# A change to a kernel

A Trainium2 kernel in raw Bass. Each change is traced through the code before it is run; then its result is given, and at the end why.

## The inputs

From the reference program:

~~~python
kernel_name = 'mk_gnn_resnorm_d2_gnn_r8_74b7f2'
~~~

The reference program's inputs, by name, type and shape:

~~~text
x: float32 [12500, 128]
src: int32 [400000]
dst: int32 [400000]
edge_attr_64: float32 [400000, 64]
L0_gnn_W1: float32 [128, 192]
L0_gnn_b1: float32 [128]
L0_gnn_W2: float32 [128, 128]
L0_gnn_b2: float32 [128]
L0_gnn_Wih: float32 [384, 128]
L0_gnn_bih: float32 [384]
L0_gnn_Whh: float32 [384, 128]
L0_gnn_bhh: float32 [384]
L1_gnn_weight: float32 [128, 128]
L1_gnn_root_weight: float32 [128, 128]
L1_gnn_bias: float32 [128]
~~~

## The kernel

This version passes the check below. Parts that the changes do not touch are left out, as marked.

~~~python
from contextlib import ExitStack
import concourse.bass as bass
from concourse import mybir
fp32 = mybir.dt.float32
fp16 = mybir.dt.float16
int32 = mybir.dt.int32
ALU = mybir.AluOpType
ACT = mybir.ActivationFunctionType
AX = mybir.AxisListType
NODES, EDGES, D, DE = 12500, 400000, 128, 64
P = 128
TILES = EDGES // P
BT = 5
BLOCKS = TILES // BT
BE = BT * P
SEGW = 32
GN = 4
# ... lines 18 to 21 left out
NP = CH * LO
GP = NP // GN
W = NP // P
GR = P // GN
# ... lines 26 to 36 left out
WB = 7
# ... lines 38 to 48 left out
C, LOS = 49, 256
RW = 2 * C
NG = NP // 2
GB = 10
PAIRS = GB // 2
PH = 32
PT = 5
PN = PT * P
OPEN = 36
ITER = 18
TAIL = BLOCKS - OPEN - ITER * PH
ACC = 1792
# ... lines 61 to 63 left out
TS = NP // P
XC = 2 * D + 1
RING = 7
# ... lines 67 to 72 left out
class Place:
# ... lines 74 to 78 left out
    def ps(self, name, cols=512):
        return self.ctx.enter_context(self.nc.psum_tensor(self.prefix + name, [P, cols], fp32))
    def sem(self, name):
        sem = self.ctx.enter_context(self.nc.semaphore(self.prefix + name))
        Place.taken.append(sem.num)
        return sem
# ... lines 85 to 88 left out
def reach(eng, sem, value):
    if not isinstance(value, int) or value > 0:
        eng.wait_ge(sem, value)
class Step:
# ... lines 93 to 96 left out
    def turn(self, ring, n, back=0):
# ... lines 98 to 100 left out
def clear_semaphores(nc):
    with nc.Block() as block:
        @block.gpsimd
        def _(pool):
# ... lines 105 to 108 left out
def tall(ap, m):
    return ap.unsqueeze(1).broadcast_to([ap.shape[0], m, ap.shape[1]])
def prologue(nc, h):
# ... lines 112 to 123 left out
    with ExitStack() as ctx:
# ... lines 125 to 130 left out
        c1, lo = dst4[:].bitcast(fp32), src4[:].bitcast(fp32)
# ... lines 132 to 141 left out
        before, less, prev = m.sb("before", [C, LOS]), m.sb("less", [C, LOS]), m.sb("prev", [C, 1])
# ... lines 143 to 149 left out
        rows, both = m.sb("rows", [P, 1]), m.sb("both", [P, 1])
# ... lines 151 to 176 left out
        made, kept, sums, moved, own_step = m.sem("made"), m.sem("kept"), m.sem("sums"), m.sem("moved"), m.sem("own_step")
# ... lines 178 to 185 left out
        def _(sp):
# ... lines 187 to 218 left out
        def _(act):
# ... lines 220 to 232 left out
            def e_copy(n):
# ... lines 234 to 237 left out
                tiles = pair_tiles(n)
# ... lines 239 to 274 left out
        def _(pool):
# ... lines 276 to 298 left out
            nc.gpsimd.affine_select(out=upper[:], in_=upper[:], compare_op=ALU.is_gt, fill=0.0, base=0,
                                    pattern=[[1, C]], channel_multiplier=-1).then_inc(masks, 1)
# ... lines 301 to 308 left out
            for t in range(GT):
                if t >= 8:
                    pool.wait_ge(wnd_turned, t // 4 - 1)
                    pool.sem_inc(own_step, 1)
# ... lines 313 to 325 left out
        def _(dve):
            V = nc.vector
            def edge_codes():
# ... lines 329 to 331 left out
                V.tensor_single_scalar(src4[:], src4[:], LOS - 1, ALU.bitwise_and).then_inc(lo_int, 1)
                dve.wait_ge(dst_in, 64)
                V.scalar_tensor_tensor(c1, dst4[:], float(C), hi4[:], ALU.mult, ALU.add).then_inc(c1_ready, 1)
# ... lines 335 to 377 left out
            def running_sum():
                dve.wait_ge(halved, 1)
                V.tensor_copy(hist2[:], psm[0:C, 0:LOS]).then_inc(scan, 1)
                dve.wait_ge(masks, 5)
                dve.wait_ge(scan, 2)
                V.tensor_tensor_scan(cum[:], hist2[:], zrow[:], 0.0, ALU.add, ALU.add).then_inc(scan, 1)
                dve.wait_ge(scan, 3)
                V.tensor_tensor(before[:], cum[:], hist2[:], ALU.subtract).then_inc(scan, 1)
            def first_edges():
                dve.wait_ge(prev_ready, 1)
                V.tensor_copy(prev[:], psm[0:C, LOS:LOS + 1]).then_inc(scan, 1)
                dve.wait_ge(scan, 5)
                V.tensor_scalar(less[:], before[:], prev[:, 0:1], -1.0, ALU.add, ALU.add).then_inc(scan, 1)
# ... lines 391 to 395 left out
            def keys(q):
# ... lines 397 to 400 left out
                V.scalar_tensor_tensor(far[:, 0:n], psc[q % 2][:, 0:n], float(-RW * 4 * P * q), iota98[:, 0:n],
                                       ALU.add, ALU.subtract).then_inc(key1_far, 1)
# ... lines 403 to 409 left out
            def verdict():
# ... lines 411 to 416 left out
                V.tensor_reduce(rows[:], deg2[:].rearrange("p t e -> p (t e)"), AX.X, ALU.add).then_inc(picked, 1)
                dve.wait_ge(picked, 1)
                V.tensor_tensor(both[:], rows[:], h.caught[:], ALU.add).then_inc(picked, 1)
                dve.wait_ge(total, 1)
                V.tensor_tensor(okays[:], okays[:], psm[0:1, 448:449], ALU.add).then_inc(told, 1)
                dve.wait_ge(told, 1)
                V.tensor_scalar(right[:], okays[:], float(2 * EDGES + BLOCKS), None, ALU.is_equal).then_inc(told, 1)
                dve.wait_ge(told, 2)
                V.tensor_copy(h.sorted[:], right[:]).then_inc(told, 1)
            def folded_weights():
                dve.wait_ge(given, 80)
                V.tensor_copy(bsum[:, 0:D], bih[:, 0:D]).then_inc(sums, 1)
                V.tensor_tensor(bsum[:, D:3 * D], bih[:, D:3 * D], bhh[:, 0:2 * D], ALU.add).then_inc(sums, 1)
                V.tensor_copy(bsum[:, 3 * D:], bhh[:, 2 * D:]).then_inc(sums, 1)
                dve.wait_ge(made, 2)
                V.tensor_copy(h.wc[:], psy[0][:, 0:3 * D]).then_inc(kept, 1)
# ... lines 433 to 436 left out
                V.tensor_tensor(h.root1[:], h.root[:], h.ident[:], ALU.add).then_inc(kept, 1)
# ... lines 438 to 455 left out
        def _(pe):
# ... lines 457 to 483 left out
            def rows_before():
                pe.wait_ge(scan, 3)
                nc.tensor.matmul(psm[0:C, LOS:LOS + 1], upper[:], cum[:, LOS - 1:LOS], start=True, stop=True).then_inc(prev_ready, 1)
            def turn_first():
                pe.wait_ge(scan, 7)
                nc.tensor.transpose(psm[:, 384:384 + C], first[:], h.ident[0:C, 0:C]).then_inc(turned, 1)
# ... lines 490 to 534 left out
    def __init__(self, i, p, tiles=PT, col=0):
        self.i, self.p, self.tiles, self.col = i, p, tiles, col
    def n(self, per, plus=0):
        return self.i * per + (self.p * per + plus)
# ... lines 539 to 555 left out
def stream(nc, h):
    with ExitStack() as ctx:
        m = Place(nc, ctx, "stream")
        acc = m.sb("acc", [P, ACC])
        sums = m.sb("sums", [P, TS, P + 1])
# ... lines 561 to 569 left out
        deg2 = m.sb("deg2", [2, PN])
        rz, nn = m.sb("rz", [P, PT, 2 * D]), m.sb("nn", [P, PT, D])
        df, vb = m.sb("df", [P, PT, D]), m.sb("vb", [P, PT, D])
        st, mv = m.sb("st", [P, PT, 6]), m.sb("mv", [P, PT, 2])
        var, std, rstd = m.sb("var", [P, PT]), m.sb("std", [P, PT]), m.sb("rstd", [P, PT])
        tt = xb = m.sb("xb", [P, PT, D])
        xtb, rb = m.sb("xtb", [D, PT, P]), m.sb("rb", [P, PT, D])
        z = [m.sb("z0", [P, PT, XC], fp16), m.sb("z1", [P, 3, XC], fp16)]
        strip = [m.sb(f"strip{k}", [P, PT, LOS], fp16) for k in range(RING)]
        late = [col1[k // 3][:, k % 3 * 3:k % 3 * 3 + 3, :] for k in range(6)] + [a_sb[0][:, 0:3, 0:LOS]]
# ... lines 580 to 584 left out
        fstd, frstd, fmid = [[m.sb(f"{x}{k}", [P, 2]) for k in range(2)] for x in ("fstd", "frstd", "fmid")]
        tiny = m.sb("tiny", [P, 1])
# ... lines 587 to 596 stand in the diff
        seg1_ready, agg_done = m.sem("seg1_ready"), m.sem("agg_done")
        twin_ready, hot_ready, a_done, a_out = m.sem("twin_ready"), m.sem("hot_ready"), m.sem("a_done"), m.sem("a_out")
        ea_ready, cleared, rolled = m.sem("ea_ready"), m.sem("cleared"), m.sem("rolled")
        xt_in, deg_in, ones_set = m.sem("xt_in"), m.sem("deg_in"), m.sem("ones_set")
        xq_turned, xq_ready, g_done, rz_ready = m.sem("xq_turned"), m.sem("xq_ready"), m.sem("g_done"), m.sem("rz_ready")
        rh_done, t_ready, n_ready, mix = m.sem("rh_done"), m.sem("t_ready"), m.sem("n_ready"), m.sem("mix")
        v_done, stats, var_ready, std_ready = m.sem("v_done"), m.sem("stats"), m.sem("var_ready"), m.sem("std_ready")
# ... lines 604 to 610 stand in the diff
        out_ready, out_stored = m.sem("out_ready"), m.sems("out_stored", 4)
        block = ctx.enter_context(nc.Block())
        LAST = [Phase(0, ITER), Phase(0, ITER + 1, 3, PN)]
        @block.sync
        def _(sp):
            def load_idx(s, n):
                k = s.c // (PH // 2) % 2
                if s.c >= PH:
                    for x in range(YR):
                        b = s.back(PH // 2 + 1 + x)
                        sp.wait_ge(gathered[b.c % YR], b.turn(YR, 16 * BT))
                sp.dma_start(idx[k][:, 0:n, :], h.src_idx[bass.ds(s.times(1), n)].rearrange("b p t -> p b t")).then_inc(idx_in[k], 16)
            def load_phase(ph):
                n = ph.tiles * P
                sp.wait_ge(g_done, ph.n(PT, 1))
                sp.dma_start(xt[:, 0:n], h.xT[:, bass.ds(ph.n(PN), n)]).then_inc(xt_in, 16)
                sp.dma_start(deg2[0:1, 0:n], h.deg[:, bass.ds(ph.n(PN), n)]).then_inc(deg_in, 16)
            def load_strip(ph, c, to, arrived):
                n, at = ph.tiles * (P // 2), ph.n(PN // 2)
                for e in range(2):
                    sp.dma_start(to[e::2, 0:ph.tiles, :],
                                 h.A[at // AG][e * C + c:e * C + c + 1, at % AG * LOS:(at % AG + n) * LOS].rearrange("a (t g l) -> (a g) t l", g=64, l=LOS)
                                 ).then_inc(arrived, 16)
            def store_r(ph):
                n = ph.tiles * P
                sp.wait_ge(r_ready, ph.n(1, 1))
                sp.dma_start(h.r[bass.ds(ph.n(PN), n), :].rearrange("(t p) f -> p t f", p=P), rb[:, 0:ph.tiles]).then_inc(r_stored, 16)
            def body(s, k=None, ph=None):
                if k == 0:
                    load_phase(ph)
                if s.c % (PH // 2) == 8 and s.c > PH // 2:
                    load_idx(s.back(-8), min(PH // 2, BLOCKS - s.c - 8))
                reach(sp, e_done, s.times(2, -2))
# ... lines 644 to 646 left out
                    for x in range(AR):
                        sp.wait_ge(a_stored[x], 16 * uses(x, PH * (ph.p + 1)))
# ... lines 649 to 663 stand in the diff
            sp.sem_inc(r_stored, 1)
            sp.wait_ge(ones_set, 1)
            sp.wait_ge(h.deg_stored, 16)
            block_loop(sp, body)
            for x in range(AR):
                sp.wait_ge(a_stored[x], 16 * uses(x, BLOCKS))
            def load_late(c):
                load_strip(LAST[1], c, late[c % RING], late_in[c % RING])
            def load_r(c):
                if c >= 2:
                    sp.wait_ge(o_ready, 2 * (c - 1))
                if c == (ITER + 1) * PN // LOS:
                    sp.wait_ge(r_stored, 16 * (ITER + 2) + 1)
                sp.dma_start(rr[c % 2], h.r[c * LOS:(c + 1) * LOS, :].rearrange("(e p) f -> p e f", e=2)).then_inc(r_in[c % 2], 16)
            def store_out(c):
                sp.wait_ge(out_ready, 2 * c + 2)
                sp.dma_start(h.out[c * LOS:(c + 1) * LOS, :].rearrange("(e p) f -> p e f", e=2), out[c % 4]
                             ).then_inc(out_stored[c % 4], 16)
            for c in range(RING - 1):
                load_late(c)
            sp.wait_ge(r_stored, 16 * (ITER + 1) + 1)
            for c in range(2):
                load_r(c)
            store_r(LAST[1])
# ... lines 688 to 694 stand in the diff
                    load_r(c + 2)
                if c >= 3:
                    store_out(c - 3)
            for c in range(C - 3, C):
                store_out(c)
            for x in range(4):
                sp.wait_ge(out_stored[x], 16 * ((C + 3 - x) // 4))
        @block.gpsimd
        def _(pool):
            def body(s, k=None, ph=None):
                if s.c < 4:
                    return
                if s.c % (PH // 2) == 0:
                    pool.wait_ge(idx_in[s.c // (PH // 2) % 2], s.turn(PH, 16))
                reach(pool, relu_done, s.times(1, 1 - YR))
                reach(pool, e_done, s.times(2, -6))
# ... lines 711 to 717 left out
        def _(act):
            def store_a(s):
                act.wait_ge(a_out, s.times(PAIRS, PAIRS))
                at = s.c * GB
                act.dma_start(h.A[at // AG][:, at % AG * LOS:(at % AG + GB) * LOS],
# ... lines 723 to 726 left out
            def gate_work(k, ph):
                T = ph.tiles
                if k == 3:
                    act.wait_ge(xq_turned, ph.n(1, 1))
                    for lo in range(0, T, 4):
                        hi = min(lo + 4, T)
                        last = nc.scalar.copy(xq[:, lo:hi, :], psw[lo // 4][:, 0:(hi - lo) * D].rearrange("p (t d) -> p t d", d=D))
                    last.then_inc(xq_ready, 1)
# ... lines 735 to 741 stand in the diff
                if k == 9:
                    act.wait_ge(var_ready, ph.n(1, 1))
                    nc.scalar.activation(std[:, 0:T], var[:, 0:T], ACT.Sqrt).then_inc(std_ready, 1)
                if k == 10:
# ... lines 746 to 758 stand in the diff
                    act.wait_ge(a_stored[s.c % AR], s.turn(AR, 16, 1))
                for j in range(PAIRS):
                    act.wait_ge(a_done, s.times(PAIRS, j + 1))
                    nc.scalar.copy(a_sb[s.c % AR][0:RW, j, :], psa[BANK[j]][0:RW, :]).then_inc(a_out, 1)
# ... lines 763 to 768 left out
            act.sem_inc(xtb_ready, 1)
            block_loop(act, body)
            store_a(Step(0, BLOCKS - 1))
            for k in range(13):
                gate_work(k, LAST[1])
            act.wait_ge(ones_set, 4)
            def keep_turned(c):
                act.wait_ge(m_turned, c + 1)
                reach(act, prod_done, c - 1)
                nc.scalar.copy(mt[c % 2], turn[c % 2][:, 0:2 * P].rearrange("p (e d) -> p e d", d=P)).then_inc(mt_ready, 1)
# ... lines 779 to 795 left out
            for x in range(AR):
                act.wait_ge(a_stored[x], 16 * uses(x, BLOCKS))
        @block.vector
        def _(dve):
# ... lines 800 to 805 left out
            def add_segment(s, at):
                dve.wait_ge(e_done, s.times(2, 4 if s.c < BLOCKS - 1 else 3))
                reach(dve, agg_done, s.times(1))
                V.tensor_tensor(acc[:, bass.ds(at, SEGW)], acc[:, bass.ds(at, SEGW)], pse[1][:, 2 * D:2 * D + SEGW],
                                ALU.add).then_inc(agg_done, 1)
            def add_gathered(s, half):
                lo, hi = ((0, 3), (3, BT))[half]
                dve.wait_ge(e_done, s.times(2, half + 1))
                if half == 0:
                    dve.wait_ge(gathered[s.c % YR], s.turn(YR, 16 * BT))
                V.tensor_tensor(yg[s.c % YR][:, lo:hi, :], pse[half][:, 0:(hi - lo) * D].rearrange("p (t d) -> p t d", d=D),
                                yg[s.c % YR][:, lo:hi, :], ALU.add).then_inc(sum_done, 1)
            def twins(s):
                w = twin[s.c % 2]
                V.tensor_copy(w[:], h.keys[:, :, bass.ds(s.times(GB), GB)].unsqueeze(3).broadcast_to([P, 2, GB, 2])
                              ).then_inc(twin_ready, 1)
# ... lines 822 to 828 stand in the diff
                V.tensor_tensor(row1[s.c % 2][:].rearrange("p g (a b) -> p g a b", b=2), paired(RW, GB),
                                twin_of(s, 0, 0, GB, RW), ALU.is_equal)
            def cols(s, half):
                lo, hi = ((0, 6), (6, GB))[half]
                V.tensor_tensor(col1[s.c % 2][:, lo:hi, :].rearrange("p g (a b) -> p g a b", b=2), paired(LOS, hi - lo),
                                twin_of(s, 1, lo, hi, LOS), ALU.is_equal).then_inc(hot_ready, 1)
# ... lines 835 to 852 stand in the diff
                    V.tensor_tensor(tt[:, t, :], tt[:, t, :], w[:, 0:D], ALU.add).then_inc(t_ready, 1)
                if k == 9:
# ... lines 855 to 857 left out
                    V.tensor_tensor(df[:, 0:T], df[:, 0:T], rz[:, 0:T, D:], ALU.mult).then_inc(mix, 1)
                    V.tensor_tensor(nn[:, 0:T], nn[:, 0:T], xq[:, 0:T], ALU.add).then_inc(mix, 1)
                    dve.wait_ge(mix, ph.n(3, 3))
                    V.tensor_tensor(vb[:, 0:T], df[:, 0:T], nn[:, 0:T], ALU.add).then_inc(v_done, 1)
# ... lines 862 to 864 left out
                    dve.wait_ge(stats, ph.n(2 * PT, T))
                    for t in range(T):
                        V.bn_aggr(mv[:, t, :], st[:, t, :]).then_inc(stats, 1)
                    dve.wait_ge(stats, ph.n(2 * PT, 2 * T))
                    V.tensor_scalar(var[:, 0:T], mv[:, 0:T, 1], EPS, None, ALU.add).then_inc(var_ready, 1)
# ... lines 870 to 883 left out
                if k == 12:
                    dve.wait_ge(r_done, ph.n(1, 1))
                    dve.wait_ge(r_stored, ph.n(16, 1))
                    for lo in range(0, T, 4):
                        hi = min(lo + 4, T)
# ... lines 889 to 891 left out
            def roll(ph):
                dve.wait_ge(g_done, ph.n(PT, PT + 1))
                dve.wait_ge(agg_done, ph.n(PH, OPEN + PH - 1))
                V.tensor_copy(acc[:, 0:PN], acc[:, PN:2 * PN]).then_inc(rolled, 1)
                dve.wait_ge(rolled, ph.n(3, 1))
                V.tensor_copy(acc[:, PN:ACC - PN], acc[:, 2 * PN:ACC]).then_inc(rolled, 1)
                dve.wait_ge(rolled, ph.n(3, 2))
                V.memset(acc[:, ACC - PN:], 0.0).then_inc(rolled, 1)
                dve.wait_ge(rolled, ph.n(3, 3))
            def body(s, k=None, ph=None):
                if s.c >= 1:
# ... lines 903 to 905 left out
                        if x == 0:
                            read_places(s, 3)
# ... lines 908 to 926 stand in the diff
                    gate_work(k, ph)
                nxt = s.back(-1)
                more = s.c < BLOCKS - 1
                add_gathered(s, 0)
                if s.c < 4:
                    V.memset(sums[:, s.c * 25:min(s.c * 25 + 25, TS), :], 0.0).then_inc(cleared, 1)
# ... lines 933 to 951 stand in the diff
                    roll(ph)
            V.memset(acc[:], 0.0).then_inc(cleared, 1)
# ... lines 954 to 957 left out
                V.memset(ea[k][DE:DE + 1], 1.0).then_inc(ea_ready, 1)
            V.memset(deg2[:], 1.0).then_inc(ones_set, 1)
# ... lines 960 to 966 stand in the diff
                cols(Step(0, 0), x)
            dve.wait_ge(cleared, 1)
            block_loop(dve, body)
# ... lines 970 to 984 stand in the diff
                V.reciprocal(inv[c % 4][:], inv[c % 4][:]).then_inc(inv_ready, 1)
            def output(c):
# ... lines 987 to 989 left out
                reach(dve, out_ready, 2 * (c - 3))
                for e in range(2):
                    V.scalar_tensor_tensor(oo[c % 4][:, e, :], psa[c % 2][:, e * D:(e + 1) * D], inv[c % 4][:, e:e + 1], rr[c % 2][:, e, :],
                                           ALU.mult, ALU.add).then_inc(o_ready, 1)
# ... lines 994 to 1000 left out
            def spread(c):
                dve.wait_ge(fstd_ready, c + 1)
                reach(dve, out_ready, 2 * (c - 1))
# ... lines 1004 to 1006 left out
                V.scalar_tensor_tensor(fmid[c % 2][:], fmv[c % 2][:, :, 0], -1.0, frstd[c % 2][:], ALU.mult, ALU.mult
                                       ).then_inc(fmid_ready, 1)
# ... lines 1009 to 1019 stand in the diff
                if c >= 3:
                    middle(c - 3)
                if 2 <= c < C + 2:
                    output(c - 2)
                if c < C:
                    invert(c)
                if 2 <= c < C + 2:
                    moments(c - 2)
        @block.tensor
        def _(pe):
            def segment(s):
                pe.wait_ge(relu_done, s.times(1, 1))
                pe.wait_ge(seg1_ready, s.times(1, 1))
                reach(pe, agg_done, s.times(1))
                pe.wait_ge(sum_done, s.times(2, 2))
                for t in range(BT):
                    last = nc.tensor.matmul(pse[1][:, 2 * D:2 * D + SEGW], hid[s.c % 2][:, t, :], seg1[s.c % 2][:, t, :],
                                            start=(t == 0), stop=(t == BT - 1))
                return last
            def edge_product(s, half):
                lo, hi = ((0, 3), (3, BT))[half]
                reach(pe, sum_done, s.times(2, half - 1))
                for t in range(lo, hi):
                    last = nc.tensor.matmul(pse[half][:, (t - lo) * D:(t - lo + 1) * D], ea[s.c % 2][:, t * P:(t + 1) * P],
                                            h.w1b[:], start=True, stop=True)
                last.then_inc(e_done, 1)
            def counts(s, j):
                if j in (0, 3):
                    pe.wait_ge(hot_ready, s.times(2, 1 if j == 0 else 2))
                reach(pe, a_out, s.times(PAIRS, SPENT[j]))
                for e in range(2):
# ... lines 1051 to 1075 stand in the diff
                        last = nc.tensor.transpose(psw[t // 4][:, t % 4 * D:(t % 4 + 1) * D],
                                                   xt[:, t * P:(t + 1) * P], h.ident[:])
# ... lines 1078 to 1090 stand in the diff
                                     stop=True).then_inc(g_done, 1)
# ... lines 1092 to 1098 stand in the diff
                    for t in range(T):
                        last = nc.tensor.matmul(psw[t // 4][:, t % 4 * D:(t % 4 + 1) * D], xtb[:, t, :], h.root1[:],
                                                start=True, stop=True)
                    last.then_inc(r_done, 1)
            def body(s, k=None, ph=None):
                units = units_of(k) if k is not None and ph.p < ITER else []
                def next_unit():
                    if units:
                        unit(ph, units.pop(0))
                pe.wait_ge(ea_in[s.c % 2], s.turn(2, 16))
# ... lines 1109 to 1119 left out
                next_unit()
                counts(s, 4)
# ... lines 1122 to 1138 stand in the diff
            for t in (1, 2):
# ... lines 1140 to 1146 stand in the diff
                pe.wait_ge(strip_in[c % RING], 32 * (C // RING) * ITER + 32 * (c // RING + 1))
# ... lines 1148 to 1165 stand in the diff
                last.then_inc(m_turned, 1)
            def product(c):
                pe.wait_ge(mt_ready, c + 1)
                reach(pe, o_ready, 2 * (c - 1))
                for e in range(2):
                    last = nc.tensor.matmul(psa[c % 2][:, e * D:(e + 1) * D], mt[c % 2][:, e, :], h.weight[:], start=True, stop=True)
                last.then_inc(prod_done, 1)
            for c in range(C + 2):
                if c < C:
                    last_unit(c)
                if c == 0:
                    gate_work(11, LAST[1])
                if 1 <= c < C + 1:
# ... lines 1179 to 1181 left out
def general(nc, h, layer):
    with ExitStack() as ctx:
# ... lines 1184 to 1193 left out
        pse = m.ps("pse", 1024)
# ... lines 1195 to 1205 left out
        def _(sp):
# ... lines 1207 to 1220 left out
        def _(pool):
            with unsorted(pool):
                with pool.Fori(0, BLOCKS) as b:
                    pool.wait_ge(loaded, (b + 1) * (32 if layer else 48))
                    pool.sem_inc(own_step, 1)
# ... lines 1226 to 1230 left out
        def _(act):
            with unsorted(act):
                with act.Fori(0, BLOCKS) as b:
                    act.wait_ge(e_done, b + 1) if layer == 0 else act.wait_ge(gathered, (b + 1) * (16 * BT))
# ... lines 1235 to 1239 left out
        def _(dve):
            V = nc.vector
            with unsorted(dve):
# ... lines 1243 to 1249 left out
                dve.sem_inc(blocks_done, 1)
                with dve.Fori(0, BLOCKS) as b:
# ... lines 1252 to 1254 left out
                    dve.sem_inc(own_step, 1)
                    with dve.Fori(0, CH // 2) as pair:
                        for k in range(2):
                            dve.wait_ge(key_ready, b * (CH + 1) + pair * 2 + (k + 1))
                            V.tensor_tensor(hot[:], wide(key[k][:], LO), tall(h.iota_lo[:], BT),
                                            ALU.is_equal).then_inc(hot_ready, 1)
                            V.tensor_scalar(key[1 - k][:], key[k][:], -float(LO), None,
                                            ALU.add).then_inc(key_ready, 1)
                            dve.wait_ge(summed, b * CH + pair * 2 + (k + 1))
                            at = bass.ds(pair * (2 * LO) + k * LO, LO)
                            V.tensor_tensor(h.agg[:, at], h.agg[:, at], psf[:, 0:LO], ALU.add).then_inc(added, 1)
                            V.tensor_tensor(dsum[:, at], dsum[:, at], psg[:, 0:LO], ALU.add).then_inc(added, 1)
                            dve.wait_ge(added, b * (2 * CH) + pair * 4 + (2 * k + 2))
                    dve.sem_inc(blocks_done, 1)
# ... lines 1269 to 1276 left out
        def _(pe):
            with unsorted(pe):
                pe.wait_ge(cleared, 4 if layer == 0 else 2)
                with pe.Fori(0, BLOCKS) as b:
                    if layer == 0:
                        pe.wait_ge(loaded, (b + 1) * 48)
                        pe.wait_ge(gathered, (b + 1) * (16 * BT))
# ... lines 1284 to 1290 left out
                    pe.sem_inc(own_step, 1)
# ... lines 1292 to 1308 left out
def recover(nc, h):
    BC = WB * P
    with ExitStack() as ctx:
# ... lines 1312 to 1316 left out
        rz = [m.sb(f"rz{k}", [P, WB, 2 * D]) for k in range(2)]
# ... lines 1318 to 1325 left out
        ones_set, ag_ready, g_done, rz_ready = m.sem("ones_set"), m.sem("ag_ready"), m.sem("g_done"), m.sem("rz_ready")
        rh_done, t_ready, n_ready = m.sem("rh_done"), m.sem("t_ready"), m.sem("n_ready")
# ... lines 1328 to 1330 left out
        xb, xtb, rb, base = xq, ag, tt, nn
# ... lines 1332 to 1343 left out
        def _(sp):
            with unsorted(sp):
# ... lines 1346 to 1357 left out
                def norm():
# ... lines 1359 to 1364 left out
                    def body(s):
                        k = s.c % 2
                        sp.wait_ge(xb_ready, s.times(WB, WB))
                        for d in range(GN):
                            sp.dma_start(h.x1.rearrange("(g w d) f -> d g w f", w=W, d=GN)[d, :, bass.ds(s.times(WB), WB), :],
                                         xb[k][d * GR:(d + 1) * GR]).then_inc(x_stored[k], 16)
# ... lines 1371 to 1381 left out
        def _(pool):
            with unsorted(pool):
# ... lines 1384 to 1390 left out
                def norm():
                    def body(s):
# ... lines 1393 to 1395 left out
                        nc.gpsimd.tensor_tensor(base[k][:], xb[k][:], tall(h.bias_b[:], WB), ALU.add).then_inc(base_ready, 1)
# ... lines 1397 to 1401 left out
        def _(act):
            with unsorted(act):
                def gate():
                    def keep(s):
                        act.wait_ge(v_done, s.times(1, 1))
                        nc.scalar.copy(h.v[:, bass.ds(s.times(WB), WB), :], vb[s.c % 2][:]).then_inc(v_kept, 1)
                    def body(s):
                        k = s.c % 2
                        reach(act, v_done, s.times(1, -1))
                        for w in range(WB):
                            act.wait_ge(g_done, s.times(WB, w + 1))
                            nc.scalar.activation(rz[k][:, w, :], psn[w][:, D:3 * D], ACT.Sigmoid).then_inc(rz_ready, 1)
                            if w == 3 and s.c >= 2:
                                keep(s.back(2))
                        act.wait_ge(t_ready, s.times(WB, WB))
# ... lines 1417 to 1420 left out
                def norm():
                    act.wait_ge(moments, 1)
                    nc.scalar.activation(std[:], var[:], ACT.Sqrt).then_inc(moments, 1)
                    def body(s):
# ... lines 1425 to 1428 left out
                        nc.scalar.copy(xtb[k][:], pst[k][:, 0:WB * P].rearrange("f (w p) -> f w p", p=P)).then_inc(xtb_ready, 1)
# ... lines 1430 to 1434 left out
        def _(dve):
            with unsorted(dve):
                def gate():
                    V = nc.vector
                    def blend(s):
                        k = s.c % 2
                        dve.wait_ge(n_ready, s.times(1, 1))
                        dve.wait_ge(xq_in[k], s.turn(2, 16))
# ... lines 1443 to 1445 left out
                        V.tensor_tensor(df[:], df[:], rz[k][:, :, D:], ALU.mult).then_inc(mix, 1)
                        V.tensor_tensor(nn[k][:], nn[k][:], xq[k][:], ALU.add).then_inc(mix, 1)
                        dve.wait_ge(mix, s.times(3, 3))
                        reach(dve, v_kept, s.times(1, -1))
                        V.tensor_tensor(vb[k][:], df[:], nn[k][:], ALU.add).then_inc(v_done, 1)
                        dve.wait_ge(v_done, s.times(1, 1))
                        dve.sem_inc(own_step, 1)
# ... lines 1453 to 1509 left out
        def _(pe):
# ... lines 1511 to 1556 left out
    f.ps = [m.ps(f"pso{k}") for k in range(2)]
# ... lines 1558 to 1582 left out
        last = nc.tensor.matmul(f.ps[k][0:SM, j * D:(j + 1) * D], f.mean[k][:, j * SM:(j + 1) * SM], h.weight[:],
                                start=True, stop=True)
# ... lines 1585 to 1589 left out
    V = nc.vector
# ... lines 1591 to 1598 left out
    V = nc.vector
# ... lines 1600 to 1674 left out
        h.whh, h.wc = m.sb("whh", [D, 3 * D]), m.sb("wc", [D, 3 * D])
        h.weight, h.root, h.root1 = m.sb("weight", [D, D]), m.sb("root", [D, D]), m.sb("root1", [D, D])
        h.bias_b, h.bias2 = m.sb("bias_b", [P, D]), m.sb("bias2", [2, 4 * D])
        h.ident, h.ones, h.ones16 = m.sb("ident", [P, P]), m.sb("ones", [P, P]), m.sb("ones16", [P, P], fp16)
        h.caught, h.sorted = m.sb("caught", [P, 1]), m.sb("sorted", [1, 1], int32)
        h.iota_lo = m.sb("iota_lo", [P, LO], fp16)
# ... lines 1681 to 1711 left out
def layouts(x, src, dst, edge_attr_64, L0_gnn_W1, L0_gnn_b1, L0_gnn_W2, L0_gnn_b2, L0_gnn_Wih, L0_gnn_bih, L0_gnn_Whh,
# ... lines 1713 to 1716 left out
    tiles = padded.reshape(GR, W, GN, D).transpose(2, 0, 1, 3).reshape(P, W, D)
# ... lines 1718 to 1742 left out
~~~

## The check

Each version is built for the chip and then run in the instruction-level simulator with its race detector on. The run must end, and the outputs must be finite and agree with the reference within bounds. A version can fail by a data race, a semaphore race, a deadlock, NaN or inf, wrong values, a read of memory that it has not written, or a refusal by the build. The simulator fills memory that was never written with NaN and refuses most reads of bytes that still belong to an earlier tile. The race detector takes semaphore waits and drains, with what follows from them, as order. Queue order serves between TensorE's matmuls and transposes, except in the row-tile case below; on another engine it does not order a compute instruction's write after an earlier compute instruction's read, whatever the distance. It also counts as data races, when nothing orders them, two engines on one PSUM bank and 32-partition quadrant, reads included; two matmuls from different row tiles of one tiling mode into one bank and quadrant; and two Pool instructions in which different Q7 cores both read or both write the same 16 partitions, the cores being counted from each operand's start partition. A wait on an engine's compute instruction covers its earlier compute instructions. Most reads of SBUF or PSUM bytes last written under another tensor's name are refused, padding included.

## Change 1, to the kernel above

~~~diff
--- before.py
+++ after.py
@@ -587,10 +587,13 @@
         pse2 = m.ps("pse", 1024)
         pse = [pse2[:, 512 * k:512 * (k + 1)] for k in range(2)]
         psa = [m.ps(f"psa{k}") for k in range(3)]
-        psw2, psw_third = m.ps("psw", 1024), m.ps("psw_third")
-        psw = [psw2[:, 0:512], psw2[:, 512:1024], psw_third[:]]
-        pair = [x[:].rearrange("p (e c) -> p e c", e=2) for x in (pse2, psw2)]
-        turn = [psw[2], psa[2]]
+        psw = [m.ps(f"psw{k}") for k in range(2)]
+        ramp_bank = m.ps("ramp")
+        ramp = ramp_bank[:, 0:LOS // 2].bitcast(fp16)
+        last_bank = [pse[0], pse[1], psw[1], psw[0]]
+        turn = [ramp_bank, psa[2]]
+        def gate_bank(ph, t):
+            return (ramp_bank, psw[1], psw[0])[t] if ph.col else psw[t % 2]
         gathered = h.gathered + m.sems("gathered_more", YR - 4)
         idx_in, ea_in, a_stored = h.idx_in, h.ea_in, m.sems("a_stored", AR)
         e_done, sum_done, relu_done = m.sem("e_done"), m.sem("sum_done"), m.sem("relu_done")
@@ -604,7 +607,7 @@
         rstd_ready, xb_ready, hi_ready, z_ready = m.sem("rstd_ready"), m.sem("xb_ready"), m.sem("hi_ready"), m.sem("z_ready")
         x_turned, xtb_ready, r_done, r_ready = m.sem("x_turned"), m.sem("xtb_ready"), m.sem("r_done"), m.sem("r_ready")
         r_stored, strip_in, late_in = m.sem("r_stored"), m.sems("strip_in", RING), m.sems("late_in", RING)
-        unit_done, unit_part, unit_added = m.sem("unit_done"), m.sem("unit_part"), m.sem("unit_added")
+        strip_done, strip_added, ramp_set = m.sem("strip_done"), m.sem("strip_added"), m.sem("ramp_set")
         r_in, inv_max, inv_ready, fmid_ready = m.sems("r_in", 2), m.sem("inv_max"), m.sem("inv_ready"), m.sem("fmid_ready")
         m_turned, mt_ready, prod_done, o_ready = m.sem("m_turned"), m.sem("mt_ready"), m.sem("prod_done"), m.sem("o_ready")
         fstats, fstd_ready, frstd_ready = m.sem("fstats"), m.sem("fstd_ready"), m.sem("frstd_ready")
@@ -649,15 +652,15 @@
                 if k == 9 and ph.p == ITER:
                     load_phase(LAST[1])
                 if k == 10 and ph.p == ITER:
-                    sp.wait_ge(unit_done, ITER * TS + 1)
+                    sp.wait_ge(strip_done, ITER * C)
                     for c in range(RING - 1):
                         load_strip(ph, c, strip[c % RING], strip_in[c % RING])
                 if k is not None and ph.p < ITER:
                     for c in strips_of(k + 1):
                         if c >= RING:
-                            sp.wait_ge(unit_done, ph.n(TS, 2 * (c - RING) + 3))
+                            sp.wait_ge(strip_done, ph.n(C, c - RING + 1))
                         elif c == 0:
-                            sp.wait_ge(unit_done, ph.n(TS, 1))
+                            reach(sp, strip_done, ph.n(C))
                         load_strip(ph, c, strip[c % RING], strip_in[c % RING])
                 if k == 12:
                     store_r(ph)
@@ -688,7 +691,7 @@
             for c in range(C):
                 if c + RING - 1 < C:
                     if c >= 1:
-                        sp.wait_ge(unit_done, ITER * TS + 1 + 2 * c)
+                        sp.wait_ge(strip_done, ITER * C + c)
                     load_strip(LAST[0], c + RING - 1, strip[(c - 1) % RING], strip_in[(c - 1) % RING])
                     load_late(c + RING - 1)
                 if c + 2 < C:
@@ -735,7 +738,7 @@
                 if 3 <= k < 3 + T:
                     t = k - 3
                     act.wait_ge(g_done, ph.n(PT, t + 2))
-                    nc.scalar.activation(rz[:, t, :], psw[(t + 2) % 3][:, D:3 * D], ACT.Sigmoid).then_inc(rz_ready, 1)
+                    nc.scalar.activation(rz[:, t, :], gate_bank(ph, t)[:, D:3 * D], ACT.Sigmoid).then_inc(rz_ready, 1)
                 if k == 8:
                     act.wait_ge(t_ready, ph.n(PT, T))
                     nc.scalar.activation(nn[:, 0:T], tt[:, 0:T], ACT.Tanh).then_inc(n_ready, 1)
@@ -746,13 +749,13 @@
                     act.wait_ge(xb_ready, ph.n(1, 1))
                     zz = z[1 if ph.col else 0]
                     if not ph.col:
-                        act.wait_ge(unit_done, ph.n(TS, 1))
+                        reach(act, strip_done, ph.n(C))
                     nc.scalar.activation(zz[:, 0:T, 0:D], xb[:, 0:T], ACT.Copy, scale=SCALE).then_inc(hi_ready, 1)
                 if k == 11:
                     act.wait_ge(x_turned, ph.n(1, 1))
                     for lo in range(0, T, 4):
                         hi = min(lo + 4, T)
-                        last = nc.scalar.copy(xtb[:, lo:hi, :], psw[lo // 4 + 1][:, 0:(hi - lo) * P].rearrange("p (t d) -> p t d", d=P))
+                        last = nc.scalar.copy(xtb[:, lo:hi, :], psw[lo // 4][:, 0:(hi - lo) * P].rearrange("p (t d) -> p t d", d=P))
                     last.then_inc(xtb_ready, 1)
             def body(s, k=None, ph=None):
                 if s.c >= AR:
@@ -822,7 +825,7 @@
             def twin_of(s, kind, lo, hi, n):
                 return twin[s.c % 2][:, kind, lo:hi, :].unsqueeze(2).broadcast_to([P, hi - lo, n // 2, 2])
             def paired(n, groups):
-                return h.iota_lo[:, 0:n].rearrange("p (a b) -> p a b", b=2).unsqueeze(1).broadcast_to([P, groups, n // 2, 2])
+                return ramp[:, 0:n].rearrange("p (a b) -> p a b", b=2).unsqueeze(1).broadcast_to([P, groups, n // 2, 2])
             def rows(s):
                 dve.wait_ge(twin_ready, s.times(1, 1))
                 reach(dve, a_done, s.times(PAIRS, -PAIRS))
@@ -835,18 +838,16 @@
             def segment_hot(s):
                 reach(dve, e_done, s.times(2))
                 V.tensor_tensor(seg1[s.c % 2][:], wide(h.seg_key[:, bass.ds(s.times(BT), BT)], SEGW),
-                                tall(h.iota_lo[:, 0:SEGW], BT), ALU.is_equal).then_inc(seg1_ready, 1)
-            def unit_first(ph, u):
-                dve.wait_ge(unit_done, ph.n(TS, u + 2))
-                V.tensor_tensor(sums[:, u, :], sums[:, u, :], psw[(u + 2) % 3][:, 0:P + 1], ALU.add).then_inc(unit_part, 1)
-            def unit_second(ph, u):
-                dve.wait_ge(unit_part, ph.n(TS, u + 1))
-                V.tensor_tensor(sums[:, u, 0:P], sums[:, u, 0:P], psw[(u + 2) % 3][:, P + 1:XC], ALU.add).then_inc(unit_added, 1)
+                                tall(ramp[:, 0:SEGW], BT), ALU.is_equal).then_inc(seg1_ready, 1)
+            def add_strip(ph, c):
+                dve.wait_ge(strip_done, ph.n(C, c + 1))
+                V.tensor_tensor(sums[:, 2 * c:2 * c + 2, :], sums[:, 2 * c:2 * c + 2, :],
+                                psw[c % 2][:, 0:2 * (P + 1)].rearrange("p (e f) -> p e f", e=2), ALU.add).then_inc(strip_added, 1)
             def gate_work(k, ph):
                 T = ph.tiles
                 if 4 <= k < 4 + T:
                     t = k - 4
-                    w = psw[(t + 2) % 3]
+                    w = gate_bank(ph, t)
                     dve.wait_ge(rz_ready, ph.n(PT, t + 1))
                     V.tensor_tensor(tt[:, t, :], rz[:, t, 0:D], w[:, 3 * D:], ALU.mult).then_inc(rh_done, 1)
                     dve.wait_ge(rh_done, ph.n(PT, t + 1))
@@ -908,19 +909,11 @@
                     elif x == 0:
                         read_places(s, 4 if k is None else min(8, BLOCKS + 1 - s.c))
                 units = units_of(k) if k is not None and ph.p < ITER else []
-                ops = [(f, u) for u in units for f in (unit_first, unit_second)]
-                order = []
-                for n, u in enumerate(units):
-                    order.append((unit_first, u))
-                    if n:
-                        order.append((unit_second, units[n - 1]))
-                if units:
-                    order.append((unit_second, units[-1]))
-                def adds(n):
-                    for _ in range(n):
-                        if order:
-                            f, u = order.pop(0)
-                            f(ph, u)
+                done = {n: u // 2 for n, u in enumerate(units) if u % 2}
+                def add_at(*slots):
+                    for n in slots:
+                        if n in done:
+                            add_strip(ph, done[n])
                 if k == 0:
                     dve.wait_ge(cleared, 5)
                 if k == 12:
@@ -933,19 +926,19 @@
                 if more:
                     twins(nxt)
                 segment_hot(s)
-                adds(1)
+                add_at(0)
                 if more:
                     rows(nxt)
-                adds(2)
+                add_at(1)
                 if more:
                     cols(nxt, 0)
                 add_gathered(s, 1)
                 if s.c >= 1:
                     add_segment(s.back(1), seg_at[x])
-                adds(3)
+                add_at(2)
                 if more:
                     cols(nxt, 1)
-                adds(99)
+                add_at(3, 4)
                 if k is not None and k != 12:
                     gate_work(k, ph)
                 if k == PH - 1:
@@ -960,7 +953,8 @@
             for k in range(2):
                 V.memset(z[k][:, :, D:D + 1], 1.0).then_inc(ones_set, 1)
             V.memset(tiny[:], EPS).then_inc(ones_set, 1)
-            dve.sem_inc(unit_added, 1)
+            V.tensor_copy(ramp_bank[:, 0:LOS // 2], h.iota_lo[:, 0:LOS].bitcast(fp32)).then_inc(ramp_set, 1)
+            dve.wait_ge(ramp_set, 1)
             twins(Step(0, 0))
             rows(Step(0, 0))
             for x in range(2):
@@ -970,15 +964,12 @@
             add_segment(Step(0, BLOCKS - 1), seg_at[TAIL % 8])
             for k in range(12):
                 gate_work(k, LAST[1])
-            def add_high(c):
-                dve.wait_ge(unit_done, ITER * TS + 2 * c + 3)
-                V.tensor_tensor(sums[:, 2 * c:2 * c + 2, :], sums[:, 2 * c:2 * c + 2, :], pair[c % 2][:, :, 0:P + 1], ALU.add
-                                ).then_inc(unit_part, 1)
-            def add_low(c):
-                dve.wait_ge(unit_part, ITER * TS + c + 1)
-                V.tensor_tensor(sums[:, 2 * c:2 * c + 2, 0:P], sums[:, 2 * c:2 * c + 2, 0:P], pair[c % 2][:, :, P + 1:XC], ALU.add
-                                ).then_inc(unit_added, 1)
+            def add_last(c):
+                dve.wait_ge(strip_done, ITER * C + c + 1)
+                V.tensor_tensor(sums[:, 2 * c:2 * c + 2, :], sums[:, 2 * c:2 * c + 2, :],
+                                last_bank[c % 4][:, 0:2 * (P + 1)].rearrange("p (e f) -> p e f", e=2), ALU.add).then_inc(strip_added, 1)
             def count(c):
+                dve.wait_ge(strip_added, ITER * C + c + 1)
                 V.tensor_scalar(inv[c % 4][:], sums[:, 2 * c:2 * c + 2, P], 1.0, SCALE, ALU.max, ALU.mult).then_inc(inv_max, 1)
             def invert(c):
                 dve.wait_ge(inv_max, c + 1)
@@ -1009,11 +1000,10 @@
             dve.wait_ge(cleared, 5)
             for c in range(C + 3):
                 if c < C:
-                    add_high(c)
+                    add_last(c)
                 if c >= 3:
                     spread(c - 3)
                 if c < C:
-                    add_low(c)
                     count(c)
                 if c == 0:
                     gate_work(12, LAST[1])
@@ -1051,25 +1041,29 @@
                     last = nc.tensor.matmul(psa[BANK[j]][0:RW, e * LOS:(e + 1) * LOS], row1[s.c % 2][:, 2 * j + e, :],
                                             col1[s.c % 2][:, 2 * j + e, :], start=True, stop=True)
                 last.then_inc(a_done, 1)
+            def accumulate(bank, e, tiles):
+                for n, (a, b) in enumerate(tiles):
+                    nc.tensor.matmul(bank[:, e * (P + 1):(e + 1) * (P + 1)], a, b[:, 0:P + 1], start=(n == 0), stop=False)
+                    last = nc.tensor.matmul(bank[:, e * (P + 1):e * (P + 1) + P], a, b[:, P + 1:XC], start=False,
+                                            stop=(n == len(tiles) - 1))
+                return last
             def unit(ph, u):
-                c = u // 2
+                c, e = u // 2, u % 2
                 if u == 0:
                     pe.wait_ge(z_ready, ph.n(1, 1))
-                if u == 1:
                     pe.wait_ge(r_ready, ph.n(1, 1))
-                if u % 2 == 0:
+                if e == 0:
                     pe.wait_ge(strip_in[c % RING], ph.n(32 * (C // RING), 32 * (c // RING + 1)))
-                if u >= 3:
-                    pe.wait_ge(unit_added, ph.n(TS, u - 1))
-                for t in range(PT):
-                    last = nc.tensor.matmul(psw[(u + 2) % 3][:, 0:XC], strip[c % RING][:, t, u % 2 * P:(u % 2 + 1) * P],
-                                            z[0][:, t, :], start=(t == 0), stop=(t == PT - 1))
-                last.then_inc(unit_done, 1)
+                    if c >= 2:
+                        pe.wait_ge(strip_added, ph.n(C, c - 1))
+                last = accumulate(psw[c % 2], e, [(strip[c % RING][:, t, e * P:(e + 1) * P], z[0][:, t, :]) for t in range(PT)])
+                if e:
+                    last.then_inc(strip_done, 1)
             def gate_work(k, ph):
                 T = ph.tiles
                 if k == 2:
                     pe.wait_ge(xt_in, ph.n(16, 16))
-                    pe.wait_ge(unit_added, ph.n(TS, 1) if not ph.col else ITER * TS + 1)
+                    reach(pe, strip_added, ph.n(C) if not ph.col else ITER * C)
                     if ph.col:
                         pe.wait_ge(r_ready, ph.n(1))
                     for t in range(T):
@@ -1078,13 +1072,13 @@
                     last.then_inc(xq_turned, 1)
                 if 3 <= k < 3 + T:
                     t = k - 3
-                    w = psw[(t + 2) % 3]
+                    w = gate_bank(ph, t)
                     if t == 0:
                         pe.wait_ge(deg_in, ph.n(16, 16))
                         pe.wait_ge(agg_done, ph.n(PH, OPEN) if not ph.col else BLOCKS)
                         pe.wait_ge(xq_ready, ph.n(1, 1))
-                    if t >= 3:
-                        pe.wait_ge(t_ready, ph.n(PT, t - 2))
+                    if t >= 2:
+                        pe.wait_ge(t_ready, ph.n(PT, t - 1))
                     nc.tensor.matmul(w[:], deg2[:, t * P:(t + 1) * P], h.bias2[:], start=True, stop=False)
                     nc.tensor.matmul(w[:, 0:3 * D], acc[:, ph.col + t * P:ph.col + (t + 1) * P], h.wc[:], start=False, stop=False)
                     nc.tensor.matmul(w[:, D:], xt[:, t * P:(t + 1) * P], h.whh[:], start=False,
@@ -1092,7 +1086,7 @@
                 if k == 10:
                     pe.wait_ge(xb_ready, ph.n(1, 1))
                     for t in range(T):
-                        last = nc.tensor.transpose(psw[t // 4 + 1][:, t % 4 * P:(t % 4 + 1) * P], xb[:, t, :], h.ident[:])
+                        last = nc.tensor.transpose(psw[t // 4][:, t % 4 * P:(t % 4 + 1) * P], xb[:, t, :], h.ident[:])
                     last.then_inc(x_turned, 1)
                 if k == 11:
                     pe.wait_ge(xtb_ready, ph.n(1, 2))
@@ -1122,17 +1116,17 @@
                 next_unit()
                 if k is not None:
                     gate_work(k, ph)
-            pe.sem_inc(unit_done, 1)
             pe.sem_inc(g_done, 1)
             pe.wait_ge(ea_ready, 4)
             pe.wait_ge(ones_set, 3)
             block_loop(pe, body)
             gate_work(2, LAST[1])
             def node_part(t):
-                w = psw[(t + 2) % 3]
+                w = gate_bank(LAST[1], t)
                 nc.tensor.matmul(w[:], deg2[:, t * P:(t + 1) * P], h.bias2[:], start=True, stop=False)
                 nc.tensor.matmul(w[:, D:], xt[:, t * P:(t + 1) * P], h.whh[:], start=False, stop=False)
             pe.wait_ge(deg_in, LAST[1].n(16, 16))
+            pe.wait_ge(seg1_ready, BLOCKS)
             node_part(0)
             segment(Step(0, BLOCKS - 1)).then_inc(e_done, 1)
             pe.wait_ge(xq_ready, LAST[1].n(1, 1))
@@ -1140,7 +1134,7 @@
                 node_part(t)
             pe.wait_ge(agg_done, BLOCKS)
             for t in range(3):
-                nc.tensor.matmul(psw[(t + 2) % 3][:, 0:3 * D], acc[:, PN + t * P:PN + (t + 1) * P], h.wc[:], start=False,
+                nc.tensor.matmul(gate_bank(LAST[1], t)[:, 0:3 * D], acc[:, PN + t * P:PN + (t + 1) * P], h.wc[:], start=False,
                                  stop=True).then_inc(g_done, 1)
             gate_work(10, LAST[1])
             def last_unit(c):
@@ -1148,18 +1142,17 @@
                 pe.wait_ge(late_in[c % RING], 32 * (c // RING + 1))
                 if c == 0:
                     pe.wait_ge(z_ready, ITER + 2)
-                if c == 1:
+                if c == 3:
                     pe.wait_ge(r_ready, ITER + 2)
-                if c >= 2:
-                    pe.wait_ge(unit_added, ITER * TS + c)
+                if c >= 4:
+                    pe.wait_ge(strip_added, ITER * C + c - 3)
                 for e in range(2):
-                    for t in range(PT + 3):
-                        a = strip[c % RING][:, t, e * P:(e + 1) * P] if t < PT else late[c % RING][:, t - PT, e * P:(e + 1) * P]
-                        b = z[0][:, t, :] if t < PT else z[1][:, t - PT, :]
-                        last = nc.tensor.matmul(pair[c % 2][:, e, 0:XC], a, b, start=(t == 0), stop=(t == PT + 2))
-                    last.then_inc(unit_done, 1)
+                    last = accumulate(last_bank[c % 4], e,
+                                      [(strip[c % RING][:, t, e * P:(e + 1) * P], z[0][:, t, :]) for t in range(PT)]
+                                      + [(late[c % RING][:, t, e * P:(e + 1) * P], z[1][:, t, :]) for t in range(3)])
+                last.then_inc(strip_done, 1)
             def turn_sums(c):
-                pe.wait_ge(unit_added, ITER * TS + c + 2)
+                pe.wait_ge(strip_added, ITER * C + c + 1)
                 reach(pe, mt_ready, c - 1)
                 for e in range(2):
                     last = nc.tensor.transpose(turn[c % 2][:, e * P:(e + 1) * P], sums[:, 2 * c + e, 0:P], h.ident[:])
~~~

### Trace

1. Hunks in order.
- PSUM: `psw2` (2 banks) and `psw_third` become `psw0`, `psw1` and `ramp`. New names are `ramp` (fp16 view), `last_bank` and `gate_bank`; `turn[0]` becomes `ramp_bank`.
- Semaphores: `unit_done/part/added` become `strip_done`, `strip_added`, `ramp_set`.
- Sync queue: strip-load waits are recounted per strip, in both the loop and the tail.
- ScalarE: the gate bank, the z wait, and the `xtb` source bank change.
- VectorE: `paired` and `segment_hot` read `ramp`. `add_strip` replaces two unit adds, with slots through `add_at`. The ramp is filled before the loop, `add_last` replaces high/low, and `count` gains a wait.
- TensorE: `accumulate`, `unit`, gate banks, transposes into `psw[t // 4]`, `seg1_ready` before `node_part(0)`, `last_unit`, and the `turn_sums` wait.

2. Space. The banks are pse2 2 + psa 3 + psw 2 + ramp 1 = 8, the same eight as before. Each new tensor is 512 fp32, one bank.

3. Is the ramp legal and exact? The write is `V.tensor_copy(ramp_bank[:, 0:LOS // 2], h.iota_lo[:, 0:LOS].bitcast(fp32))`: 128 fp32 words, a 4-byte dtype as PSUM writes need. Word 0 packs 0.0 and 1.0, giving 0x3C000000, and later words are also normal floats, so no NaN or subnormal passes through. Reads are fp16 from PSUM at element alignment, allowed by the Trainium skill's PSUM page. That page also limits VectorE to one PSUM tensor input. `rows` and `cols` pair the ramp with `twin` in SBUF, and `segment_hot` pairs it with `h.seg_key`, also SBUF. All 256 fp16 columns are written under this name, and `dve.wait_ge(ramp_set, 1)` precedes the first `rows`.

4. Can another engine touch the ramp bank while VectorE reads it? `gate_bank` gives it only when `ph.col` is set, which is LAST[1], run after the loop. First write: `node_part(0)`, after `pe.wait_ge(seg1_ready, BLOCKS)`. One increment per block gives 625. In block 624 `more` is false, so no `rows` or `cols` follows `segment_hot(624)`, and the 625th increment covers every earlier ramp read. VectorE reaches it without needing that TensorE write, as `add_segment` of the last block comes later. Closed by that wait.

5. Accumulation. For e=0: columns 0..128 with start, then 0..127 without; bits are set, so low parts add. For e=1: start clears the bank's bits but not its data, overwrites 129..257, then adds to 129..256. No e=0 column is written after that, so clearing is harmless. The end is 258 of 512 columns. Column 128 is in no matmul that has stop set; the skill's PSUM page says `last_mm` has no observable effect on hardware. The low part b[:, 129:257] is 128 wide, and the count column enters once. Sums equal the earlier ones up to rounding.

6. Bank reuse across units. c=0: psw[0], c=1: psw[1]; both follow `r_ready, ph.n(1, 1)`, which covers the r reads of both banks. c=2 waits `strip_added` p*49+1, so strip 0 is read. c=25 waits p*49+24, strip 23 read. c=48 waits p*49+47, strip 46 read. VectorE waits `strip_done` p*49+c+1, signalled only after e=1, so it never reads a bank mid-strip.

7. Does every strip get added? `done` maps odd units to slots, and `add_at` covers slots 0..4. `units_of` is left out. 98 units over k=12..31 is 20 blocks of at most 5, which agrees with the existing `r_ready` wait at unit 1. The printed lines do not show a sixth slot.

8. Deadlock through slots? Old `adds(1)` waited on slot 0, `adds(2)` on slot 1, `adds(3)` up to slot 3; the new waits are at the same place or later. An even unit 2c needs unit 2c-3, three slots earlier: slot 3 needs `add_at(0)`, slot 4 needs `add_at(1)`, slot 2 needs the previous block's slot 4. Each is reached by VectorE without the waiting unit. At k=12, unit 0 now needs `r_ready`. VectorE does gate 12 ahead of `add_gathered`, and needs only `r_done` from block 11. No cycle.

9. `sums` read-modify-write across phases. `add_strip(p, c)` reads what phase p-1 wrote. TensorE's k=2 line `reach(pe, strip_added, ph.n(C) ...)` waits for all 49p adds before any later strip, and VectorE's `strip_done` wait inherits that. Phase 0 has `cleared` 5. The tail's `add_last(0)` inherits ITER*C = 882 from LAST[0].

10. Gate banks. In the loop, t=0..4 use psw 0,1,0,1,0. t=2 waits `t_ready` +1, so tile 0 is read; t=4 waits +3, so tile 2 is read. t=0 waits `xq_ready`, after the ScalarE copies from both banks. VectorE finishes tile t-2 at block t+2 and TensorE needs it at the end of block t+3, so it progresses. The k=10 transposes follow `xb_ready`, past every gate read. The k=11 matmuls follow `xtb_ready`, past the copies from `psw[lo // 4]`. In LAST[1], tile 0 is ramp, tile 1 psw[1] and tile 2 psw[0]; the last two follow `xq_ready`, and psw[1]'s old r data was read before `r_ready, ph.n(1)`.

11. Strip loads and z. Load c≥7 waits p*49+c-6, so strip c-7 is consumed; c=7 waits +1. c=0 waits for the whole previous phase. Tail: at c=1 the load goes to slot 0 after 882+1. ScalarE rewrites z[0] after `strip_done` p*49, when all readers are done. At p=0, skipping is right, as nothing has read it.

12. Tail banks. c=0,1 use pse halves, after `agg_done` BLOCKS, which VectorE issues after its last `add_gathered`. c=2 uses psw[1], whose gate reads precede `xb_ready`. c=3 uses psw[0] after `r_ready` ITER+2; gate 11 is issued at c=0, so the wait can be met. c=4 waits 882+1, strip 0; c=48 waits 882+45, strip 44. Four banks match c % 4.

13. Tail consumers. `count(c)` waits `strip_added` 882+c+1 before reading column P. `turn_sums(c)` waits the same value, the right one with the old offset increment gone. `turn[0]` = ramp bank is free once `xb_ready` is met, and later reuse has `mt_ready`. `inv[c % 4]` is rewritten two iterations after `output(c-4)`; `moments(c-4)` has to follow that output's completion, though its wait is in left-out lines. Of the adds, `last_unit(c)` itself waits only for strip c-4's, and the `turn_sums` calls issued before it reach only to strip c-2's, so no cycle forms with `add_last(c)`.

14. Weighing. No fault was found. The riskiest new access is TensorE's write of the ramp bank in `node_part(0)`, closed by `pe.wait_ge(seg1_ready, BLOCKS)`. What remains open is the left-out `units_of` (slots above 4) and unseen uses of removed names. The forecast is that it passes.

Verdict before the run: it passes the check (chance of passing: 86 in 100).

### Result

The version passed the check. It also gave the right result on a Trainium2 chip.

## Why change 1 passed

A near version failed with a data race:

~~~text
PsumBankConflict: PSUM bank conflict (core 0): PE WRITE(stream_ramp) and the earlier DVE READ(stream_ramp) both use PSUM bank 7, partitions 0-31, and nothing orders them: the earlier instruction is DVE instruction #6703 and engine PE is only synchronized with DVE instructions through #6701.
Prior Instruction I-43937 : DVE TensorTensor wait:S[stream_e_done]>=1248 out=[dt.float32@stream_seg10_set:[[160, 128], [1, 160]]] in=[dt.float16@seg_key_set+3120:[[3125, 128], [1, 5], [0, 32]], dt.float16@stream_ramp_set:[[1024, 128], [0, 5], [1, 32]]] op=AluOpType.is_equal  update:S[stream_seg1_ready]++1
[cut]
~~~

From that version to this one:

~~~diff
--- before.py
+++ after.py
@@ -1127,4 +1127,5 @@
                 nc.tensor.matmul(w[:, D:], xt[:, t * P:(t + 1) * P], h.whh[:], start=False, stop=False)
             pe.wait_ge(deg_in, LAST[1].n(16, 16))
+            pe.wait_ge(seg1_ready, BLOCKS)
             node_part(0)
             segment(Step(0, BLOCKS - 1)).then_inc(e_done, 1)
~~~

The riskiest place is the shared bank `ramp_bank`. VectorE compares against `ramp` through the whole block loop, and then TensorE overwrites the bank with tile 0 of `LAST[1]` in `node_part(0)`.

`pe.wait_ge(seg1_ready, BLOCKS)` orders the two. `segment_hot` increments `seg1_ready` once per block, so 625 is reached only when the compare of block 624 is complete. In that block `more` is false, so no later `rows` or `cols` reads the ramp, and the wait covers VectorE's earlier reads.

The near version differs only in lacking that line. Its message names the pair: a TensorE write of `stream_ramp`, and VectorE instruction #6703, which waits for `stream_e_done` at 1248 = 2·624 and increments `stream_seg1_ready`. That is `segment_hot` of block 624. TensorE was synchronized only through #6701. `segment` has its own `seg1_ready` wait, but it is issued after `node_part(0)`, and the `deg_in` wait just before counts DMA arrivals.

The rule comes from the check and the PSUM skill page: two engines on one bank and quadrant must be ordered, reads included. The page says the chip does not arbitrate such a collision. The near version was not run on a chip as far as is shown; the passing one was right there.

The trace in hindsight. The forecast was right. Step 4 decided it: it found the last ramp reader, counted 625 increments and quoted the closing line, the very one the near version lacks. One false detail is in step 8, "needs only `r_done` from block 11": at `k == 12` VectorE also waits for `r_stored` at 16p + 1, met by the initial increment and the stores of earlier phases, so there is still no cycle. Step 7 rested on the left-out `units_of`, and step 13 left the wait before `inv` is rewritten to unprinted lines. The pass settles both doubts for the simulator, as well as the unseen uses of removed names.

To carry over. When a constant read throughout a loop shares a PSUM bank with a later TensorE output, find its last reader in the final iteration. Check that TensorE passes a wait that covers that reader (such as one on its own increment or on a later compute instruction's of that engine) before its first write, since a wait placed after that write comes too late.
